# A change to a kernel

A Trainium2 kernel in raw Bass for eight cores. Each change is traced through the code before it is run; then its result is given, and at the end why.

## The inputs

From the reference program:

~~~python
kernel_name = 'mk_seq_postln_d1_jaxref_2048_64ac91'
~~~

The reference program's inputs, by name, type and shape, before any split over the cores:

~~~text
L0_attn_x: float32 [1, 8192, 2048]
L0_attn_Wq: float32 [2048, 2048]
L0_attn_Wk: float32 [2048, 2048]
L0_attn_Wv: float32 [2048, 2048]
L0_attn_Wo: float32 [2048, 2048]
L0_attn_dog_params: float32 [32, 7]
L0_attn_sinks: float32 [32]
L0_ffn_weight: float32 [2048, 2048]
L0_ffn_lora_A: float32 [8, 16, 2048]
L0_ffn_lora_B: float32 [8, 2048, 16]
L0_ffn_router_w: float32 [8, 2048]
~~~

## The kernel

This version passes the check below. Parts that the changes do not touch are left out, as marked.

~~~python
import numpy as np
import contextlib
import collections
import concourse.bass as bass
import concourse.mybir as mybir
from concourse.bass_utils import run_bass_kernel_spmd
F32 = mybir.dt.float32
BF16 = mybir.dt.bfloat16
ALU = mybir.AluOpType
ACT = mybir.ActivationFunctionType
NCORES = 8
DM = 2048
TOWN = 1024
TALL = 1536
NPAIR = 16
NI = 16
BIG = 1.0e30
HUGE = 3.0e38
EPS = 1e-5
SCALE = 64 ** -0.5
SQ2 = float(np.sqrt(2.0))
GW = 768
ENGINE_SEM = {"T": "sT", "V": "sV", "S": "sS", "G": "sG"}
DMA_RING = {"Y": [f"dY{i}" for i in range(12)], "G": [f"dG{i}" for i in range(16)]}
ALL_SEMS = list(ENGINE_SEM.values()) + DMA_RING["Y"] + DMA_RING["G"]
class Plan:
    def __init__(self):
        self.queue = {e: [] for e in "TVSGY"}
        self.value = {s: 0 for s in ALL_SEMS}
        self.waited = {e: {} for e in "TVSGY"}
        self.turn = {"Y": 0, "G": 0}
    def put(self, eng, fn, after=(), mark=False, dma=False):
        after = [t for t in after if t is not None]
        signal = None
        if dma:
            ring = DMA_RING[eng]
            sem = ring[self.turn[eng] % len(ring)]
            self.turn[eng] += 1
            if self.value[sem]:
                after.append((sem, self.value[sem]))
            self.value[sem] += 16
            signal = (sem, 16)
        elif mark:
            sem = ENGINE_SEM[eng]
            self.value[sem] += 1
            signal = (sem, 1)
        waits = []
        for s, v in after:
            if eng == "T" and s == "sT":
                continue
            if self.waited[eng].get(s, 0) < v:
                self.waited[eng][s] = v
                waits.append((s, v))
        self.queue[eng].append((fn, waits, signal))
        return (signal[0], self.value[signal[0]]) if signal else None
    def emit(self, block, sems):
        def runner(items):
            def run(eng):
                for fn, waits, signal in items:
                    for s, v in waits:
                        eng.wait_ge(sems[s], v)
                    ins = fn(eng)
                    if signal is not None:
                        ins.then_inc(sems[signal[0]], signal[1])
            return run
        block.tensor(runner(self.queue["T"]))
# ... lines 67 to 70 left out
class Feed:
    def __init__(self):
        self.work = collections.deque()
        self.debt = 0.0
    def add(self, name, gen):
        self.work.append((name, gen))
    def one(self):
        try:
            self.debt -= next(self.work[0][1])
        except StopIteration:
            self.work.popleft()
    def run(self, cols):
        self.debt += cols
        while self.work and self.debt > 0:
            self.one()
        if not self.work:
            self.debt = 0.0
    def until(self, names):
        while any(name in names for name, _ in self.work):
            self.one()
    def drain(self):
        while self.work:
            self.one()
        self.debt = 0.0
def build_program(nc):
    x_in = nc.dram_tensor("xt", [3 * 128, NI * 512], F32, kind="ExternalInput")
    xr_in = nc.dram_tensor("xr", [TOWN, DM], F32, kind="ExternalInput")
    wq_in = nc.dram_tensor("wq", [NPAIR * 128, NI * 128], F32, kind="ExternalInput")
    wk_in = nc.dram_tensor("wk", [NPAIR * 128, NI * 128], F32, kind="ExternalInput")
    wv_in = nc.dram_tensor("wv", [8 * 128, NI * 256], F32, kind="ExternalInput")
    wo_in = nc.dram_tensor("wo", [4 * 128, NI * 512], F32, kind="ExternalInput")
    wt_in = nc.dram_tensor("wt", [4 * 128, NI * 512], F32, kind="ExternalInput")
    ar_in = nc.dram_tensor("ar", [128, NI * 136], F32, kind="ExternalInput")
    bt_in = nc.dram_tensor("bt", [128, DM], F32, kind="ExternalInput")
    dog_in = nc.dram_tensor("dog", [32, 8], F32, kind="ExternalInput")
    snk_in = nc.dram_tensor("snk", [128, 32], F32, kind="ExternalInput")
    cid_in = nc.dram_tensor("cid", [32, 4], F32, kind="ExternalInput")
    y_out = nc.dram_tensor("y", [TOWN, DM], F32, kind="ExternalOutput")
    g_dram = nc.dram_tensor("gscr", [2 * 32, GW], F32, kind="Internal")
    NB = 106400
    sb = nc.alloc_sbuf_tensor("sb", [128, NB], BF16)
    sf = sb.bitcast(F32)
    NF = NB // 2
    top = [0]
    def take(n):
        off = top[0]
        top[0] += (n + 15) // 16 * 16
        assert top[0] <= NB, top[0]
        return off
    XT = [take(8192) for _ in range(3)]
    AT = take(16384)
    WO0 = take(8192)
    LATE0 = top[0]
    WK, WQ = [0, 0], [0, 0]
    WK[0], WQ[0] = take(2048), take(2048)
    WK[1], WQ[1] = take(2048), take(2048)
    WV = [take(4096) for _ in range(2)]
    LATE1 = top[0]
    KT = [take(1536) for _ in range(2)]
    QT = [take(1024) for _ in range(2)]
    VS = [take(3072) for _ in range(2)]
    PB = [[take(642) for _ in range(3)], [take(642) for _ in range(6)]]
    PT = [[take(2560) for _ in range(2)] for _ in range(2)]
    BI = [[take(2 * 642) for _ in range(2)] for _ in range(2)]
    HB = [[take(2 * 512) for _ in range(2)] for _ in range(2)]
    SX = [take(2 * 642) for _ in range(2)]
    LATE2 = top[0]
    IDB = take(128)
    NSK = take(2 * 32)
    STA = [take(2 * 8) for _ in range(4)]
    LNS = [take(2 * 32) for _ in range(8)]
    DGP = SX[1]
    SETUP = PT[0][0]
    WO = [WO0] + XT
    R1 = [WV[0], WK[0], WV[1], WK[1]] + [LATE1 + 4096 * t for t in range(4)]
    WT = [LATE1 + 16384, WO0, XT[0], XT[1]]
    ART = LATE1 + 16384 + 8192
    BTT = ART + 2176
    YB = [BTT + 2048, BTT + 4096]
    SCX = [YB[1] + 2048 + 128 * k for k in range(4)]
    SCT = [SCX[3] + 128 + 128 * k for k in range(8)]
    RTS = [SCT[7] + 128 + 128 * k for k in range(2)]
    assert LATE0 + 16384 <= LATE1 and RTS[1] + 128 <= LATE2
    def b(off, *dims, row=0, rows=128):
        return bass.AP(sb, row * NB + off, [[NB, rows]] + [list(d) for d in dims])
    def f(off, *dims, row=0, rows=128):
        return bass.AP(sf, row * NF + off // 2, [[NF, rows]] + [list(d) for d in dims])
    ctx = contextlib.ExitStack()
    psP = [ctx.enter_context(nc.psum_tensor(f"psP{i}", [128, 512], F32)) for i in range(3)]
    psT = ctx.enter_context(nc.psum_tensor("psT", [128, 1024], BF16))
    psS = [ctx.enter_context(nc.psum_tensor(f"psS{i}", [128, 1024], F32)) for i in range(2)]
    sems = {s: ctx.enter_context(nc.semaphore(s)) for s in ALL_SEMS}
    def p(t, off, *dims, row=0, rows=128):
        pitch = 1024 if t is psT or t is psS[0] or t is psS[1] else 512
        return bass.AP(t, row * pitch + off, [[pitch, rows]] + [list(d) for d in dims])
    plan = Plan()
    put = plan.put
    def load_cast(dst, src, row0, cols, width, after=(), c0=0):
        return put("G", lambda g: g.dma_start(
            out=b(dst, [1, width]),
            in_=bass.AP(src, row0 * cols + c0, [[cols, 128], [1, width]])),
            after=after, dma=True)
    wk_tok, wq_tok, wv_tok = {}, {}, {}
    wk_done, wq_done, wv_done = {}, {}, {}
    x_tok = [[None] * 4 for _ in range(3)]
    def load_wk(pr):
        wk_tok[pr] = [load_cast(WK[pr % 2] + 512 * j, wk_in, pr * 128, NI * 128, 512,
                                after=[wk_done.get(pr - 2)], c0=512 * j) for j in range(4)]
    def load_wq(pr):
        wq_tok[pr] = [load_cast(WQ[pr % 2] + 512 * j, wq_in, pr * 128, NI * 128, 512,
                                after=[wq_done.get(pr - 2)], c0=512 * j) for j in range(4)]
    def load_wv(g):
        wv_tok[g] = [load_cast(WV[g % 2] + 512 * j, wv_in, g * 128, NI * 256, 512,
                               after=[wv_done.get(g - 2)], c0=512 * j) for j in range(8)]
    def load_x(blk):
        for q in range(4):
            x_tok[blk][q] = load_cast(XT[blk] + q * 2048, x_in, blk * 128, NI * 512, 2048,
                                      c0=q * 2048)
# ... lines 189 to 195 left out
    def fill_zero(g):
        regs["zero"] = g.alloc_register("fillzero")
        return g.reg_mov(regs["zero"], 0.0)
# ... lines 199 to 202 left out
        base=0, channel_multiplier=1), after=[t_i0], mark=True)
    DST, TA, TB, GG, GH = [SETUP + 2 * GW * k for k in range(5)]
# ... lines 205 to 215 left out
    def col(k, n=1, step=1):
        return f(DGP + 2 * k, [step, n], rows=32)
    def vop(fn, *after):
        return put("V", fn, after=after, mark=True)
    def sop(fn, *after):
        return put("S", fn, after=after, mark=True)
    t_neg = vop(lambda v: v.tensor_scalar_mul(f(NSK, [1, 32]), f(NSK, [1, 32]), -1.0), t_snk)
# ... lines 223 to 231 left out
    tl = sop(lambda s: s.activation(lz, dz, ACT.Ln), t)
# ... lines 233 to 247 left out
    t_fl = vop(lambda v: v.tensor_scalar(flg, col(8), 0.0, BIG, ALU.is_equal, ALU.mult), t_cid)
    def row(off, c0=0, n=GW):
        return f(off + 2 * c0, [1, n], rows=32)
    t1 = sop(lambda s: s.activation(row(TA), row(DST), ACT.Square, bias=col(26),
                                    scale=col(24)), t_dst, t_ab)
    t1 = sop(lambda s: s.activation(row(TA), row(TA), ACT.Exp, scale=-1.0), t1)
    t2 = sop(lambda s: s.activation(row(TB), row(DST), ACT.Square, bias=col(27),
                                    scale=col(25)), t_dst, t_ab)
    t2 = sop(lambda s: s.activation(row(TB), row(TB), ACT.Exp, scale=-1.0), t2)
# ... lines 257 to 263 left out
    t_g = [put("Y", lambda y, k=k: y.dma_start(
        out=bass.AP(g_dram, k * 32 * GW, [[GW, 32], [1, GW]]), in_=row([GG, GH][k])),
        after=[t_gh], dma=True) for k in range(2)]
    t_pz = [vop(lambda v, k=k: v.memset(p(psS[k], 192 + 640, [1, 1]), 0.0)) for k in range(2)]
    bias_tok, halo_tok = {}, {}
    ttr_last, ttr_halo_last, sink_tok = {}, {}, {}
    def load_bias(pr, gate=None):
        for hh in range(2):
            h = 2 * pr + hh
            sink_tok[pr, hh] = put("S", lambda s, h=h, pr=pr, hh=hh: s.activation(
                f(BI[pr % 2][hh] + 2 * 640, [1, 1]), f(NSK + 2 * h, [1, 1]), ACT.Copy),
                after=[t_neg, ttr_last.get(pr - 2)], mark=True)
            bias_tok[pr, hh] = put("Y", lambda y, h=h, pr=pr, hh=hh: y.dma_start(
                out=f(BI[pr % 2][hh], [1, 640]),
                in_=bass.AP(g_dram, h * GW, [[1, 128], [1, 640]])),
                after=[t_g[0], ttr_last.get(pr - 2), gate], dma=True)
            halo_tok[pr, hh] = put("Y", lambda y, h=h, pr=pr, hh=hh: y.dma_start(
                out=f(HB[pr % 2][hh], [1, 512]),
                in_=bass.AP(g_dram, (32 + h) * GW, [[1, 128], [1, 512]])),
                after=[t_g[1], ttr_halo_last.get(pr - 2), gate], dma=True)
    load_bias(0)
    banks = list(psP)
    bank_free = dict.fromkeys(range(3))
    bank_ready = collections.deque(range(3))
    def next_bank():
        k = bank_ready.popleft()
        return k, banks[k]
    def release(k, tok):
        bank_free[k] = tok
        bank_ready.append(k)
        return tok
    def bank_ap(bank, *dims, rows=128):
        tens, off = bank if isinstance(bank, tuple) else (bank, 0)
        return p(tens, off, *dims, rows=rows)
    k_tok, q_tok, v_tok = {}, {}, {}
    s_last, pv_last = {}, {}
    def k_group(pr, blk):
        k, bank = next_bank()
        for i in range(NI):
            tok = put("T", lambda t, i=i: t.matmul(
                bank_ap(bank, [1, 512]), b(WK[pr % 2] + i * 128, [1, 128]),
                b(XT[blk] + i * 512, [1, 512]), start=(i == 0), stop=(i == NI - 1)),
                after=[wk_tok[pr][i // 4], x_tok[blk][i // 4], bank_free[k]], mark=(i == NI - 1))
            yield 512
        wk_done[pr] = tok
        k_tok[pr, blk] = release(k, put("S", lambda s: s.activation(
            b(KT[pr % 2] + blk * 512, [1, 512]), bank_ap(bank, [1, 512]), ACT.Copy),
            after=[tok, s_last.get(pr - 2)], mark=True))
    def q_group(pr, blk):
        k, bank = next_bank()
        for i in range(NI):
            tok = put("T", lambda t, i=i: t.matmul(
                bank_ap(bank, [1, 512]), b(WQ[pr % 2] + i * 128, [1, 128]),
                b(XT[blk + 1] + i * 512, [1, 512]), start=(i == 0), stop=(i == NI - 1)),
                after=[wq_tok[pr][i // 4], x_tok[blk + 1][i // 4], bank_free[k]],
                mark=(i == NI - 1))
            yield 512
        wq_done[pr] = tok
        q_tok[pr, blk] = release(k, put("S", lambda s: s.activation(
            b(QT[pr % 2] + blk * 512 + 127, [128, 4], [-1, 128]),
            bank_ap(bank, [128, 4], [1, 128]), ACT.Copy,
            scale=-SCALE), after=[tok, s_last.get(pr - 2)], mark=True))
    def v_group(g, tile):
        k, bank = next_bank()
        blk, part = tile // 4, tile % 4
        for i in range(NI):
            tok = put("T", lambda t, i=i: t.matmul(
                bank_ap(bank, [1, 256]), b(XT[blk] + i * 512 + part * 128, [1, 128]),
                b(WV[g % 2] + i * 256, [1, 256]), start=(i == 0), stop=(i == NI - 1)),
                after=[wv_tok[g][i // 2], x_tok[blk][i // 4], bank_free[k]], mark=(i == NI - 1))
            yield 256
        wv_done[g] = tok
        v_tok[g, tile] = release(k, put("S", lambda s: s.activation(
            b(VS[g % 2] + tile * 256, [1, 256]), bank_ap(bank, [1, 256]), ACT.Copy),
            after=[tok, pv_last.get(2 * g - 3)], mark=True))
    steps = [(pr, n, c) for pr in range(NPAIR) for n in range(2) for c in range(4)]
    s_tok, e_tok, norm_tok, tr_tok = {}, {}, {}, {}
    at_tok = {}
    def scores(u):
        pr, n, c = steps[u]
        tile = n * 4 + c
        for part in range(2):
            for hh in range(2):
                c0, w = 320 * part, 320
                s_tok[u, hh] = put("T", lambda t, hh=hh, c0=c0, w=w: t.matmul(
                    p(psS[hh], 192 + c0, [1, w]),
                    b(QT[pr % 2] + tile * 128, [1, 128], row=64 * hh, rows=64),
                    b(KT[pr % 2] + tile * 128 + c0, [1, w], row=64 * hh, rows=64),
                    start=True, stop=True, tile_position=(64 * hh, 0)),
                    after=[k_tok[pr, n], k_tok[pr, n + 1], q_tok[pr, n], t_pz[hh],
                           ttr_tok.get((u - 1, hh))], mark=(part == 1))
        s_last[pr] = s_tok[u, 1]
    def bias_min(u, hh):
        pr, n, c = steps[u]
        st = STA[u % 4]
        sx = SX[hh]
        halo = (4 - c) * 128 if n == 0 else 0
        first = None
        if halo:
            first = put("V", lambda v: v.tensor_tensor_reduce(
                out=f(sx, [1, halo]), in0=p(psS[hh], 192, [1, halo]),
                in1=f(HB[pr % 2][hh], [1, halo]), scale=1.0, scalar=HUGE,
                op0=ALU.add, op1=ALU.min, accum_out=f(st + 4 * hh, [1, 1])),
                after=[s_tok[u, hh], halo_tok[pr, hh], e_tok.get((u - 1, hh))], mark=True)
            ttr_halo_last[pr] = first
        init = f(st + 4 * hh, [1, 1]) if halo else HUGE
        ttr_last[pr] = ttr_tok[u, hh] = put("V", lambda v: v.tensor_tensor_reduce(
            out=f(sx + 2 * halo, [1, 641 - halo]), in0=p(psS[hh], 192 + halo, [1, 641 - halo]),
            in1=f(BI[pr % 2][hh] + 2 * halo, [1, 641 - halo]), scale=1.0, scalar=init,
            op0=ALU.add, op1=ALU.min, accum_out=f(st + 4 * hh + 2, [1, 1])),
            after=[s_tok[u, hh], bias_tok[pr, hh], sink_tok[pr, hh], first,
                   e_tok.get((u - 1, hh))], mark=True)
    ttr_tok = {}
    def pslot(u, hh):
        return PB[hh][u % (3, 6)[hh]]
    def by_dma(u, hh):
        return hh == 1 and 0 < steps[u][0] < 15
    def exponent(u, hh):
        st = STA[u % 4]
        e_tok[u, hh] = put("S", lambda s: s.activation(
            b(pslot(u, hh), [1, 641]), f(SX[hh], [1, 641]), ACT.Exp,
            bias=f(st + 4 * hh + 2, [1, 1]), scale=-1.0,
            accum_out=f(st + 8 + 2 * hh, [1, 1])),
            after=[ttr_tok[u, hh], tr_tok.get((u - (3, 6)[hh], hh))], mark=True)
    def normalise(u):
        st = STA[u % 4]
        rec = put("V", lambda v: v.reciprocal(f(st + 12, [1, 2]), f(st + 8, [1, 2])),
                  after=[e_tok[u, 0], e_tok[u, 1]], mark=True)
        for hh in range(2):
            pb = pslot(u, hh)
            norm_tok[u, hh] = put("V", lambda v, hh=hh, pb=pb: v.tensor_scalar_mul(
                b(pb, [1, 640]), b(pb, [1, 640]), f(st + 12 + 2 * hh, [1, 1])),
                after=[rec, e_tok[u, hh]], mark=True)
            if by_dma(u, hh):
                pr, n, c = steps[u]
                pt_tok[u, hh] = tr_tok[u, hh] = put("Y", lambda y, hh=hh, pb=pb, n=n, c=c:
                    y.dma_start_transpose(out=b(PT[n][hh] + c * 640, [128, 5], [1, 128]),
                                          in_=b(pb, [1, 640])),
                    after=[norm_tok[u, hh], pv_last.get((pr - 1, n))], dma=True)
    def transpose(u, hh):
        for k in range(5):
            tr_tok[u, hh] = put("T", lambda t, k=k: t.transpose(
                p(psT, k * 128, [1, 128]), b(pslot(u, hh) + k * 128, [1, 128]),
                b(IDB, [1, 128])), after=[norm_tok[u, hh], psT_free[0], t_id],
                mark=(k == 4))
    psT_free = [None]
    pt_tok = {}
    def unload(u, hh):
        pr, n, c = steps[u]
        dst = b(PT[n][hh] + c * 640, [1, 640])
        src = p(psT, 0, [1, 640])
        after = [tr_tok[u, hh], pv_last.get((pr - 1, n))]
        if hh == 1:
            tok = put("V", lambda v: v.tensor_copy(dst, src), after=after, mark=True)
        else:
            tok = put("S", lambda s: s.activation(dst, src, ACT.Copy), after=after, mark=True)
        pt_tok[u, hh] = psT_free[0] = tok
    def pv(pr, n):
        g = pr // 2
        u = pr * 8 + n * 4
        k, bank = next_bank()
        ready = [pt_tok[u + c, hh] for c in range(4) for hh in range(2)]
        for kb in (3, 4, 2, 5, 1, 6, 0, 7):
            c0, c1 = max(0, kb - 4), min(3, kb)
            for hh in range(2):
                tok = put("T", lambda t, hh=hh, kb=kb, c0=c0, c1=c1: t.matmul(
                    p(bank, c0 * 128, [1, (c1 - c0 + 1) * 128], row=64 * hh, rows=64),
                    b(VS[g % 2] + (n * 4 + kb) * 256 + ((2 * pr + hh) % 4) * 64, [1, 64]),
                    b(PT[n][hh] + c0 * 640 + (kb - c0) * 128, [512, c1 - c0 + 1], [1, 128]),
                    start=(kb == 3), stop=(kb == 7), tile_position=(0, 64 * hh)),
                    after=ready + [v_tok[g, n * 4 + kb], bank_free[k]], mark=(kb == 7))
        pv_last[pr, n] = tok
        if n == 1:
            pv_last[pr] = tok
        at_tok[pr, n] = release(k, put("V", lambda v: v.tensor_copy(
            b(AT + pr * 1024 + n * 512, [1, 512]), p(bank, 0, [1, 512])),
            after=[tok], mark=True))
    wo_tok, wt_tok = {}, {}
    wo_done = {}
    r_tok = {}
    ln_tok = {}
    stat_tok = {}
    def wo_mm(t, oc, i, k, bank, first, last):
        return put("T", lambda e: e.matmul(
            bank_ap(bank, [1, 512]), b(AT + i * 1024 + t * 128, [1, 128]),
            b(WO[oc] + i * 512, [1, 512]), start=first, stop=last),
            after=[wo_tok[oc][i], at_tok[i, t // 4], bank_free[k]], mark=last)
    def wo_group(t, oc, i0=0, i1=NI):
        k, bank = next_bank()
        for i in range(i0, i1):
            tok = wo_mm(t, oc, i, k, bank, i == i0, i == i1 - 1)
            yield 512
        wo_done[oc] = tok
        add_chunk(t, oc, k, bank, tok, 0, i1 == NI)
        if i1 == NI:
            left[t] -= 1
            if not left[t]:
                norm1(t)
    left = [4] * 8
    def add_chunk(t, oc, k, bank, tok, which, whole=True):
        rc = R1[t] + oc * 1024
        r = release(k, put("V", lambda v: v.tensor_tensor(
# ... lines 466 to 470 left out
        stat_tok[t] = put("V", lambda v: v.bn_stats(
            f(LNS[t] + 12 * oc, [1, 6]), f(rc, [1, 512])), after=[r], mark=True)
    def ln_scales(t, which):
        ls = LNS[t]
        a = put("V", lambda v: v.bn_aggr(f(ls + 48, [1, 2]), f(ls, [1, 24])),
                after=[stat_tok[t]], mark=True)
        e = put("V", lambda v: v.tensor_scalar_add(f(ls + 52, [1, 1]), f(ls + 50, [1, 1]), EPS),
                after=[a], mark=True)
# ... lines 479 to 483 left out
    def norm1(t):
        ls = LNS[t]
        rs = ln_scales(t, 0)
        ln_tok[t] = r_tok[t] = put("V", lambda v: v.tensor_scalar(
            f(R1[t], [1, DM]), f(R1[t], [1, DM]), f(ls + 48, [1, 1]), f(ls + 56, [1, 1]),
            ALU.subtract, ALU.mult), after=[rs, stat_tok[t]], mark=True)
        if t in (4, 5):
            y_cast(t)
    def y_cast(t):
        yb_tok[t] = put("S", lambda s: s.activation(b(YB[t % 2], [1, DM]), f(R1[t], [1, DM]),
                                                    ACT.Copy),
                        after=[ln_tok[t], yb_free[t % 2], late_tok[0]], mark=True)
    yt_tok = {}
    def y_transpose(t, half):
        for k in range(8):
            tok = put("T", lambda e, k=k: e.transpose(
# ... lines 500 to 510 left out
    def router(t):
        k, bank = next_bank()
        for i in range(NI):
            tok = put("T", lambda e, i=i: e.matmul(
                bank_ap(bank, [1, 136]), b(AT + i * 1024 + t * 128, [1, 128]),
                b(ART + i * 136, [1, 136]), start=(i == 0), stop=(i == NI - 1)),
                after=[art_tok[0], yt_tok[t], bank_free[k]], mark=(i == NI - 1))
        rs = RTS[t % 2]
        tens, off = bank if isinstance(bank, tuple) else (bank, 0)
        lg, mx, rep, mr, ex, wd = (f(rs + 16 * j, [1, 8]) for j in range(6))
        nm, dn = f(rs + 96, [1, 1]), f(rs + 98, [1, 1])
        w1 = vop(lambda v: v.tensor_copy(lg, p(tens, off, [1, 8])), tok, scx_tok.get(t - 2))
        w2 = vop(lambda v: v.max(out=mx, in_=lg), w1)
        w3 = vop(lambda v: v.tensor_copy(f(rs + 32, [1, 2]), f(rs + 16, [1, 2])), w2, t_rep[t % 2])
# ... lines 525 to 537 left out
    def scx_transpose(t):
        tok = put("T", lambda e: e.transpose(
            p(psT, 0, [1, 128]), b(SCX[t % 4], [1, 128]), b(IDB, [1, 128])),
            after=[scx_tok[t], psT_free[0], t_id], mark=True)
        scx_free[t % 4] = tok
        sct_tok[t] = psT_free[0] = put("S", lambda s: s.activation(
            b(SCT[t], [1, 128]), p(psT, 0, [1, 128]), ACT.Copy), after=[tok], mark=True)
    def ffn_main(t, oc):
        k, bank = next_bank()
# ... lines 547 to 551 left out
        return k, bank
    def ffn_low(t, oc, k, bank):
        tok = put("T", lambda e: e.matmul(
            bank_ap(bank, [1, 512]), b(SCT[t], [1, 128]), b(BTT + oc * 512, [1, 512]),
            start=False, stop=True), after=[sct_tok[t], btt_tok[0]], mark=True)
        add_chunk(t, oc, k, bank, tok, 1)
        if oc == 3:
            norm2(t)
    out_tok = []
    def norm2(t):
# ... lines 562 to 565 left out
            shift = put("V", lambda v: v.scalar_tensor_tensor(
                out=f(ls + 58, [1, 1]), in0=f(ls + 48, [1, 1]), scalar=-1.0,
                in1=f(ls + 56, [1, 1]), op0=ALU.mult, op1=ALU.mult), after=[rs], mark=True)
        for half in range(2):
# ... lines 570 to 575 left out
                tok = put("V", lambda v, half=half: v.tensor_scalar(
                    f(R1[t] + half * 2048, [1, 1024]), f(R1[t] + half * 2048, [1, 1024]),
                    f(ls + 48, [1, 1]), f(ls + 56, [1, 1]), ALU.subtract, ALU.mult),
                    after=[rs, stat_tok[t]], mark=True)
            out_tok.append(put("Y", lambda y, half=half: y.dma_start(
                out=bass.AP(y_out, t * 128 * DM + half * 1024, [[DM, 128], [1, 1024]]),
                in_=f(R1[t] + half * 2048, [1, 1024])), after=[tok], dma=True))
    feed = Feed()
    def k_or_q(kind, pr, blk):
        feed.add((kind, pr, blk), (k_group if kind == "k" else q_group)(pr, blk))
    def v_tiles(g, tiles):
        for tl in tiles:
            feed.add(("v", g, tl), v_group(g, tl))
    late_tok = [None]
    art_tok, btt_tok = [None], [None]
    t_rep = [None, None]
    def load_r(t, eng, after):
        r_tok[t] = put(eng, lambda e: e.dma_start(
            out=f(R1[t], [1, DM]),
            in_=bass.AP(xr_in, t * 128 * DM, [[DM, 128], [1, DM]])), after=after, dma=True)
    def load_wo(oc, after=()):
        wo_tok[oc] = [load_cast(WO[oc] + 512 * j, wo_in, oc * 128, NI * 512, 512, after=after,
                                c0=512 * j) for j in range(16)]
    def in_turn(*gens):
        live = list(gens)
        while live:
            for gen in list(live):
                for _ in range(4):
                    if next(gen, None) is None:
                        live.remove(gen)
                        break
            yield 0
    feed.add("start", in_turn(k_group(0, 0), k_group(1, 0)))
    v_tiles(0, range(4))
    feed.add("start", in_turn(k_group(0, 1), q_group(0, 0), k_group(1, 1)))
    feed.drain()
    def window_work(pr):
        if pr == 0:
            v_tiles(0, range(4, 8))
        k_or_q("k", pr, 2)
        k_or_q("q", pr, 1)
        if pr and pr % 2 == 0:
            v_tiles(pr // 2, range(6, 8))
        if pr + 1 < NPAIR:
            if pr:
                k_or_q("k", pr + 1, 0)
                k_or_q("k", pr + 1, 1)
            k_or_q("q", pr + 1, 0)
        if pr % 2 == 0:
            v_tiles(pr // 2, range(8, 12))
        elif pr // 2 + 1 < 8:
            v_tiles(pr // 2 + 1, range(6))
        if pr == 15:
            for t, oc in EARLY:
                feed.add(("w", t, oc), wo_group(t, oc, 0, NI - 1))
    EARLY = [(0, 0), (1, 0), (2, 0), (0, 1)]
    LATER = [(3, 0), (1, 1), (2, 1), (3, 1)]
    pending_pv = collections.deque()
    def pv_due(u):
        if pending_pv and u >= pending_pv[0][0]:
            _, pr, n = pending_pv.popleft()
            feed.until([("v", pr // 2, tl) for tl in range(4 * n, 4 * n + 8)])
            pv(pr, n)
            if pr == 15 and n == 0:
                for (t, oc), (t2, oc2) in zip(LATER, EARLY):
                    feed.add(("w", t, oc), wo_group(t, oc))
                    feed.add(("w", t2, oc2), wo_group(t2, oc2, NI - 1, NI))
                for oc in (2, 3):
                    for t in range(4):
                        feed.add(("w", t, oc), wo_group(t, oc))
    U = len(steps) - 1
    for u, (pr, n, c) in enumerate(steps):
        if n == 0 and c == 0:
            feed.until([("k", pr, 0), ("k", pr, 1), ("q", pr, 0)])
            window_work(pr)
            quota = (57344 if pr == 0 else 65536) / 8
        if n == 1 and c == 0:
            feed.until([("k", pr, 2), ("q", pr, 1)])
            if pr + 2 < NPAIR:
                load_wk(pr + 2)
                load_wq(pr + 2)
            if pr == 14:
                load_r(1, "G", [wk_done[14], wq_done[14]])
            if pr == 15:
                load_r(3, "G", [wk_done[15], wq_done[15]])
                load_wo(3, [wk_done[15], wq_done[15], wv_done[7]])
        scores(u)
        if u > 1:
            transpose(u - 2, 0)
            unload(u - 2, 0)
        bias_min(u, 0)
        bias_min(u, 1)
        feed.run(quota * 0.25)
        exponent(u, 0)
        feed.run(quota * 0.2)
        if u > 1 and not by_dma(u - 2, 1):
            transpose(u - 2, 1)
            unload(u - 2, 1)
        exponent(u, 1)
        if u:
            normalise(u - 1)
        if c == 3:
            pending_pv.append((u + (5 if by_dma(u, 1) else 3), pr, n))
        pv_due(u)
        feed.run(quota * 0.55)
        if n == 0 and c == 0 and pr + 1 < NPAIR:
            load_bias(pr + 1, x_tok[2][3] if pr == 0 else None)
        if n == 0 and c == 2 and pr % 2 == 1:
            if pr // 2 + 2 < 8:
                load_wv(pr // 2 + 2)
            if pr == 13:
                load_r(0, "G", [wv_done[6]])
            if pr == 15:
                load_r(2, "G", [wv_done[7]])
        if n == 1 and c == 3:
            if pr == 2:
                load_wo(0)
            if pr == 14:
                feed.until([("k", 15, 0), ("k", 15, 1), ("q", 15, 0)])
                load_wo(1, [wk_done[15], wv_done[7]])
                load_wo(2, [wq_done[15], wv_done[7]])
    normalise(U)
    for u in (U - 1, U):
        for hh in range(2):
            transpose(u, hh)
            unload(u, hh)
            feed.run(4096)
    pv_due(U + 3)
    late = [pv_last[15], at_tok[15, 1], e_tok[U, 0], e_tok[U, 1]]
    for t in range(4, 8):
        load_r(t, "Y", late)
# ... lines 707 to 709 left out
    late_tok[0] = at_tok[15, 1]
    for k in range(2):
        t_rep[k] = vop(lambda v, k=k: v.memset(f(RTS[k] + 32, [1, 8]), HUGE), *late)
    for i in range(4):
        banks.append((psS[i // 2], 512 * (i % 2)))
        release(3 + i, ttr_tok[U, i // 2])
    feed.drain()
    y_cast(0)
    y_cast(1)
    idx = 0
    for oc in range(4):
# ... lines 721 to 739 left out
    for oc in range(1, 4):
# ... lines 741 to 751 left out
        for oc in range(4):
            ffn_low(t, oc, *ffn_main(t, oc))
    def finish_all(y):
        ins = None
        for s in DMA_RING["Y"]:
            if plan.value[s]:
                ins = y.wait_ge(sems[s], plan.value[s])
        return ins
# ... lines 760 to 764 left out
def kernel(L0_attn_x, L0_attn_Wq, L0_attn_Wk, L0_attn_Wv, L0_attn_Wo,
# ... lines 766 to 768 left out
    x = np.asarray(L0_attn_x, dtype=f32).reshape(8192, DM)
    def cols(w, width):
        w = np.asarray(w, dtype=f32)
        n = w.shape[1] // width
        return np.ascontiguousarray(
            w.reshape(NI, 128, n, width).transpose(2, 1, 0, 3).reshape(n * 128, NI * width))
# ... lines 775 to 791 left out
    def flip(a):
        return np.ascontiguousarray(a.reshape(-1, 128, DM)[:, ::-1]).reshape(-1, DM)
# ... lines 794 to 796 left out
        halo = x[c * TOWN - 512:c * TOWN] if c else np.zeros((512, DM), f32)
# ... lines 798 to 808 left out
~~~

## The check

Each version is built for the chip and then run in the instruction-level simulator with its race detector on. The run must end, and the outputs must be finite and agree with the reference within bounds. A version can fail by a data race, a semaphore race, a deadlock, NaN or inf, wrong values, a read of memory that it has not written, or a refusal by the build. The simulator fills memory that was never written with NaN and refuses most reads of bytes that still belong to an earlier tile.

## Change 1, to the kernel above

~~~diff
--- before.py
+++ after.py
@@ -20,6 +20,8 @@
 SCALE = 64 ** -0.5
 SQ2 = float(np.sqrt(2.0))
 GW = 768
+PBN = (2, 7)
+T0, T1 = 128, 768
 ENGINE_SEM = {"T": "sT", "V": "sV", "S": "sS", "G": "sG"}
 DMA_RING = {"Y": [f"dY{i}" for i in range(12)], "G": [f"dG{i}" for i in range(16)]}
 ALL_SEMS = list(ENGINE_SEM.values()) + DMA_RING["Y"] + DMA_RING["G"]
@@ -71,27 +73,22 @@
 class Feed:
     def __init__(self):
         self.work = collections.deque()
-        self.debt = 0.0
-    def add(self, name, gen):
-        self.work.append((name, gen))
-    def one(self):
-        try:
-            self.debt -= next(self.work[0][1])
-        except StopIteration:
-            self.work.popleft()
-    def run(self, cols):
-        self.debt += cols
-        while self.work and self.debt > 0:
-            self.one()
-        if not self.work:
-            self.debt = 0.0
-    def until(self, names):
-        while any(name in names for name, _ in self.work):
-            self.one()
+        self.live = None
+    def add(self, unit):
+        self.work.append(unit)
+    def begin(self, bank=None):
+        self.live = self.work.popleft()(bank) if self.work else None
+    def run(self, cols=None):
+        while self.live is not None and (cols is None or cols > 0):
+            done = next(self.live, None)
+            if done is None:
+                self.live = None
+            elif cols is not None:
+                cols -= done
     def drain(self):
         while self.work:
-            self.one()
-        self.debt = 0.0
+            self.begin()
+            self.run()
 def build_program(nc):
     x_in = nc.dram_tensor("xt", [3 * 128, NI * 512], F32, kind="ExternalInput")
     xr_in = nc.dram_tensor("xr", [TOWN, DM], F32, kind="ExternalInput")
@@ -129,9 +126,9 @@
     KT = [take(1536) for _ in range(2)]
     QT = [take(1024) for _ in range(2)]
     VS = [take(3072) for _ in range(2)]
-    PB = [[take(642) for _ in range(3)], [take(642) for _ in range(6)]]
+    PB = [[take(642) for _ in range(PBN[0])], [take(642) for _ in range(PBN[1])]]
     PT = [[take(2560) for _ in range(2)] for _ in range(2)]
-    BI = [[take(2 * 642) for _ in range(2)] for _ in range(2)]
+    BI = [[take(2 * 640) for _ in range(2)] for _ in range(2)]
     HB = [[take(2 * 512) for _ in range(2)] for _ in range(2)]
     SX = [take(2 * 642) for _ in range(2)]
     LATE2 = top[0]
@@ -156,12 +153,13 @@
     def f(off, *dims, row=0, rows=128):
         return bass.AP(sf, row * NF + off // 2, [[NF, rows]] + [list(d) for d in dims])
     ctx = contextlib.ExitStack()
-    psP = [ctx.enter_context(nc.psum_tensor(f"psP{i}", [128, 512], F32)) for i in range(3)]
-    psT = ctx.enter_context(nc.psum_tensor("psT", [128, 1024], BF16))
-    psS = [ctx.enter_context(nc.psum_tensor(f"psS{i}", [128, 1024], F32)) for i in range(2)]
+    psP = ctx.enter_context(nc.psum_tensor("psP", [128, 512], F32))
+    psV = ctx.enter_context(nc.psum_tensor("psT", [128, 512], F32))
+    psT = psV.bitcast(BF16)
+    psS = [ctx.enter_context(nc.psum_tensor(f"psS{i}", [128, 1536], F32)) for i in range(2)]
     sems = {s: ctx.enter_context(nc.semaphore(s)) for s in ALL_SEMS}
     def p(t, off, *dims, row=0, rows=128):
-        pitch = 1024 if t is psT or t is psS[0] or t is psS[1] else 512
+        pitch = 1024 if t is psT else 1536 if t is psS[0] or t is psS[1] else 512
         return bass.AP(t, row * pitch + off, [[pitch, rows]] + [list(d) for d in dims])
     plan = Plan()
     put = plan.put
@@ -264,15 +262,11 @@
     t_g = [put("Y", lambda y, k=k: y.dma_start(
         out=bass.AP(g_dram, k * 32 * GW, [[GW, 32], [1, GW]]), in_=row([GG, GH][k])),
         after=[t_gh], dma=True) for k in range(2)]
-    t_pz = [vop(lambda v, k=k: v.memset(p(psS[k], 192 + 640, [1, 1]), 0.0)) for k in range(2)]
     bias_tok, halo_tok = {}, {}
     ttr_last, ttr_halo_last, sink_tok = {}, {}, {}
     def load_bias(pr, gate=None):
         for hh in range(2):
             h = 2 * pr + hh
-            sink_tok[pr, hh] = put("S", lambda s, h=h, pr=pr, hh=hh: s.activation(
-                f(BI[pr % 2][hh] + 2 * 640, [1, 1]), f(NSK + 2 * h, [1, 1]), ACT.Copy),
-                after=[t_neg, ttr_last.get(pr - 2)], mark=True)
             bias_tok[pr, hh] = put("Y", lambda y, h=h, pr=pr, hh=hh: y.dma_start(
                 out=f(BI[pr % 2][hh], [1, 640]),
                 in_=bass.AP(g_dram, h * GW, [[1, 128], [1, 640]])),
@@ -282,23 +276,25 @@
                 in_=bass.AP(g_dram, (32 + h) * GW, [[1, 128], [1, 512]])),
                 after=[t_g[1], ttr_halo_last.get(pr - 2), gate], dma=True)
     load_bias(0)
-    banks = list(psP)
-    bank_free = dict.fromkeys(range(3))
-    bank_ready = collections.deque(range(3))
-    def next_bank():
-        k = bank_ready.popleft()
+    banks = [(psP, 0)] + [(psS[i // 3], 512 * (i % 3)) for i in range(6)]
+    bank_free = dict.fromkeys(range(7))
+    bank_ready = collections.deque(range(7))
+    def next_bank(k=None):
+        if k is None:
+            k = bank_ready.popleft()
+        else:
+            bank_ready.remove(k)
         return k, banks[k]
     def release(k, tok):
         bank_free[k] = tok
         bank_ready.append(k)
         return tok
     def bank_ap(bank, *dims, rows=128):
-        tens, off = bank if isinstance(bank, tuple) else (bank, 0)
-        return p(tens, off, *dims, rows=rows)
+        return p(bank[0], bank[1], *dims, rows=rows)
     k_tok, q_tok, v_tok = {}, {}, {}
     s_last, pv_last = {}, {}
-    def k_group(pr, blk):
-        k, bank = next_bank()
+    def k_group(pr, blk, k=None):
+        k, bank = next_bank(k)
         for i in range(NI):
             tok = put("T", lambda t, i=i: t.matmul(
                 bank_ap(bank, [1, 512]), b(WK[pr % 2] + i * 128, [1, 128]),
@@ -309,8 +305,8 @@
         k_tok[pr, blk] = release(k, put("S", lambda s: s.activation(
             b(KT[pr % 2] + blk * 512, [1, 512]), bank_ap(bank, [1, 512]), ACT.Copy),
             after=[tok, s_last.get(pr - 2)], mark=True))
-    def q_group(pr, blk):
-        k, bank = next_bank()
+    def q_group(pr, blk, k=None):
+        k, bank = next_bank(k)
         for i in range(NI):
             tok = put("T", lambda t, i=i: t.matmul(
                 bank_ap(bank, [1, 512]), b(WQ[pr % 2] + i * 128, [1, 128]),
@@ -323,68 +319,88 @@
             b(QT[pr % 2] + blk * 512 + 127, [128, 4], [-1, 128]),
             bank_ap(bank, [128, 4], [1, 128]), ACT.Copy,
             scale=-SCALE), after=[tok, s_last.get(pr - 2)], mark=True))
-    def v_group(g, tile):
-        k, bank = next_bank()
-        blk, part = tile // 4, tile % 4
-        for i in range(NI):
-            tok = put("T", lambda t, i=i: t.matmul(
-                bank_ap(bank, [1, 256]), b(XT[blk] + i * 512 + part * 128, [1, 128]),
-                b(WV[g % 2] + i * 256, [1, 256]), start=(i == 0), stop=(i == NI - 1)),
-                after=[wv_tok[g][i // 2], x_tok[blk][i // 4], bank_free[k]], mark=(i == NI - 1))
-            yield 256
+    def v_group(g, tile, k=None):
+        k, bank = next_bank(k)
+        tens, off = bank
+        for half in range(2):
+            blk, part = (tile + half) // 4, (tile + half) % 4
+            for i in range(NI):
+                tok = put("T", lambda t, i=i, half=half, blk=blk, part=part: t.matmul(
+                    p(tens, off + 256 * half, [1, 256]),
+                    b(XT[blk] + i * 512 + part * 128, [1, 128]),
+                    b(WV[g % 2] + i * 256, [1, 256]), start=(i == 0), stop=(i == NI - 1)),
+                    after=[wv_tok[g][i // 2], x_tok[blk][i // 4], bank_free[k]],
+                    mark=(half == 1 and i == NI - 1))
+                yield 256
         wv_done[g] = tok
-        v_tok[g, tile] = release(k, put("S", lambda s: s.activation(
-            b(VS[g % 2] + tile * 256, [1, 256]), bank_ap(bank, [1, 256]), ACT.Copy),
+        v_tok[g, tile] = v_tok[g, tile + 1] = release(k, put("S", lambda s: s.activation(
+            b(VS[g % 2] + tile * 256, [1, 512]), bank_ap(bank, [1, 512]), ACT.Copy),
             after=[tok, pv_last.get(2 * g - 3)], mark=True))
     steps = [(pr, n, c) for pr in range(NPAIR) for n in range(2) for c in range(4)]
     s_tok, e_tok, norm_tok, tr_tok = {}, {}, {}, {}
     at_tok = {}
     def scores(u):
         pr, n, c = steps[u]
-        tile = n * 4 + c
-        for part in range(2):
+        free = [bank_free[k] for k in range(1, 7)]
+        after = [k_tok[pr, n], k_tok[pr, n + 1], q_tok[pr, n]]
+        for which, base, c0, w in ((0, T0, 0, 384), (0, T0, 384, 256),
+                                   (1, T1, 0, 256), (1, T1, 256, 384)):
+            tile = n * 4 + c + which
             for hh in range(2):
-                c0, w = 320 * part, 320
-                s_tok[u, hh] = put("T", lambda t, hh=hh, c0=c0, w=w: t.matmul(
-                    p(psS[hh], 192 + c0, [1, w]),
+                bank = 3 * hh + (base + c0) // 512
+                tok = put("T", lambda t, hh=hh, base=base, c0=c0, w=w, tile=tile: t.matmul(
+                    p(psS[hh], base + c0, [1, w]),
                     b(QT[pr % 2] + tile * 128, [1, 128], row=64 * hh, rows=64),
                     b(KT[pr % 2] + tile * 128 + c0, [1, w], row=64 * hh, rows=64),
                     start=True, stop=True, tile_position=(64 * hh, 0)),
-                    after=[k_tok[pr, n], k_tok[pr, n + 1], q_tok[pr, n], t_pz[hh],
-                           ttr_tok.get((u - 1, hh))], mark=(part == 1))
-        s_last[pr] = s_tok[u, 1]
+                    after=after + [free[bank]], mark=(which == 1))
+                if which == 1:
+                    s_tok[u + (c0 > 0), hh] = tok
+        s_last[pr] = s_tok[u + 1, 1]
     def bias_min(u, hh):
         pr, n, c = steps[u]
         st = STA[u % 4]
         sx = SX[hh]
+        h = 2 * pr + hh
+        base = T1 if c % 2 else T0
         halo = (4 - c) * 128 if n == 0 else 0
         first = None
+        init = f(NSK + 2 * h, [1, 1])
         if halo:
-            first = put("V", lambda v: v.tensor_tensor_reduce(
-                out=f(sx, [1, halo]), in0=p(psS[hh], 192, [1, halo]),
-                in1=f(HB[pr % 2][hh], [1, halo]), scale=1.0, scalar=HUGE,
+            first = put("V", lambda v, init=init: v.tensor_tensor_reduce(
+                out=f(sx, [1, halo]), in0=p(psS[hh], base, [1, halo]),
+                in1=f(HB[pr % 2][hh], [1, halo]), scale=1.0, scalar=init,
                 op0=ALU.add, op1=ALU.min, accum_out=f(st + 4 * hh, [1, 1])),
-                after=[s_tok[u, hh], halo_tok[pr, hh], e_tok.get((u - 1, hh))], mark=True)
+                after=[s_tok[u, hh], halo_tok[pr, hh], t_neg, e_tok.get((u - 1, hh))],
+                mark=True)
             ttr_halo_last[pr] = first
-        init = f(st + 4 * hh, [1, 1]) if halo else HUGE
-        ttr_last[pr] = ttr_tok[u, hh] = put("V", lambda v: v.tensor_tensor_reduce(
-            out=f(sx + 2 * halo, [1, 641 - halo]), in0=p(psS[hh], 192 + halo, [1, 641 - halo]),
-            in1=f(BI[pr % 2][hh] + 2 * halo, [1, 641 - halo]), scale=1.0, scalar=init,
+            init = f(st + 4 * hh, [1, 1])
+        tok = put("V", lambda v: v.tensor_tensor_reduce(
+            out=f(sx + 2 * halo, [1, 640 - halo]), in0=p(psS[hh], base + halo, [1, 640 - halo]),
+            in1=f(BI[pr % 2][hh] + 2 * halo, [1, 640 - halo]), scale=1.0, scalar=init,
             op0=ALU.add, op1=ALU.min, accum_out=f(st + 4 * hh + 2, [1, 1])),
-            after=[s_tok[u, hh], bias_tok[pr, hh], sink_tok[pr, hh], first,
-                   e_tok.get((u - 1, hh))], mark=True)
+            after=[s_tok[u, hh], bias_tok[pr, hh], first, t_neg, e_tok.get((u - 1, hh))],
+            mark=True)
+        ttr_last[pr] = ttr_tok[u, hh] = tok
+        for k in ((1, 2) if c % 2 else (0,)):
+            bank_free[1 + 3 * hh + k] = tok
     ttr_tok = {}
     def pslot(u, hh):
-        return PB[hh][u % (3, 6)[hh]]
+        return PB[hh][u % PBN[hh]]
     def by_dma(u, hh):
         return hh == 1 and 0 < steps[u][0] < 15
     def exponent(u, hh):
+        pr, n, c = steps[u]
         st = STA[u % 4]
+        if n == 0 and c == 0:
+            sink_tok[hh] = put("S", lambda s: s.activation(
+                f(SX[hh] + 2 * 640, [1, 1]), f(NSK + 2 * (2 * pr + hh), [1, 1]), ACT.Copy),
+                after=[t_neg, e_tok.get((u - 1, hh))], mark=True)
         e_tok[u, hh] = put("S", lambda s: s.activation(
             b(pslot(u, hh), [1, 641]), f(SX[hh], [1, 641]), ACT.Exp,
             bias=f(st + 4 * hh + 2, [1, 1]), scale=-1.0,
             accum_out=f(st + 8 + 2 * hh, [1, 1])),
-            after=[ttr_tok[u, hh], tr_tok.get((u - (3, 6)[hh], hh))], mark=True)
+            after=[ttr_tok[u, hh], sink_tok[hh], tr_tok.get((u - PBN[hh], hh))], mark=True)
     def normalise(u):
         st = STA[u % 4]
         rec = put("V", lambda v: v.reciprocal(f(st + 12, [1, 2]), f(st + 8, [1, 2])),
@@ -421,23 +437,22 @@
     def pv(pr, n):
         g = pr // 2
         u = pr * 8 + n * 4
-        k, bank = next_bank()
         ready = [pt_tok[u + c, hh] for c in range(4) for hh in range(2)]
         for kb in (3, 4, 2, 5, 1, 6, 0, 7):
             c0, c1 = max(0, kb - 4), min(3, kb)
             for hh in range(2):
                 tok = put("T", lambda t, hh=hh, kb=kb, c0=c0, c1=c1: t.matmul(
-                    p(bank, c0 * 128, [1, (c1 - c0 + 1) * 128], row=64 * hh, rows=64),
+                    p(psV, c0 * 128, [1, (c1 - c0 + 1) * 128], row=64 * hh, rows=64),
                     b(VS[g % 2] + (n * 4 + kb) * 256 + ((2 * pr + hh) % 4) * 64, [1, 64]),
                     b(PT[n][hh] + c0 * 640 + (kb - c0) * 128, [512, c1 - c0 + 1], [1, 128]),
                     start=(kb == 3), stop=(kb == 7), tile_position=(0, 64 * hh)),
-                    after=ready + [v_tok[g, n * 4 + kb], bank_free[k]], mark=(kb == 7))
+                    after=ready + [v_tok[g, n * 4 + kb], psT_free[0]], mark=(kb == 7))
         pv_last[pr, n] = tok
         if n == 1:
             pv_last[pr] = tok
-        at_tok[pr, n] = release(k, put("V", lambda v: v.tensor_copy(
-            b(AT + pr * 1024 + n * 512, [1, 512]), p(bank, 0, [1, 512])),
-            after=[tok], mark=True))
+        at_tok[pr, n] = psT_free[0] = put("V", lambda v: v.tensor_copy(
+            b(AT + pr * 1024 + n * 512, [1, 512]), p(psV, 0, [1, 512])),
+            after=[tok], mark=True)
     wo_tok, wt_tok = {}, {}
     wo_done = {}
     r_tok = {}
@@ -448,8 +463,8 @@
             bank_ap(bank, [1, 512]), b(AT + i * 1024 + t * 128, [1, 128]),
             b(WO[oc] + i * 512, [1, 512]), start=first, stop=last),
             after=[wo_tok[oc][i], at_tok[i, t // 4], bank_free[k]], mark=last)
-    def wo_group(t, oc, i0=0, i1=NI):
-        k, bank = next_bank()
+    def wo_group(t, oc, i0=0, i1=NI, k=None):
+        k, bank = next_bank(k)
         for i in range(i0, i1):
             tok = wo_mm(t, oc, i, k, bank, i == i0, i == i1 - 1)
             yield 512
@@ -516,7 +531,7 @@
                 b(ART + i * 136, [1, 136]), start=(i == 0), stop=(i == NI - 1)),
                 after=[art_tok[0], yt_tok[t], bank_free[k]], mark=(i == NI - 1))
         rs = RTS[t % 2]
-        tens, off = bank if isinstance(bank, tuple) else (bank, 0)
+        tens, off = bank
         lg, mx, rep, mr, ex, wd = (f(rs + 16 * j, [1, 8]) for j in range(6))
         nm, dn = f(rs + 96, [1, 1]), f(rs + 98, [1, 1])
         w1 = vop(lambda v: v.tensor_copy(lg, p(tens, off, [1, 8])), tok, scx_tok.get(t - 2))
@@ -581,11 +596,15 @@
                 out=bass.AP(y_out, t * 128 * DM + half * 1024, [[DM, 128], [1, 1024]]),
                 in_=f(R1[t] + half * 2048, [1, 1024])), after=[tok], dma=True))
     feed = Feed()
-    def k_or_q(kind, pr, blk):
-        feed.add((kind, pr, blk), (k_group if kind == "k" else q_group)(pr, blk))
-    def v_tiles(g, tiles):
+    def k_unit(pr, blk):
+        feed.add(lambda k: k_group(pr, blk, k))
+    def q_unit(pr, blk):
+        feed.add(lambda k: q_group(pr, blk, k))
+    def v_units(g, tiles):
         for tl in tiles:
-            feed.add(("v", g, tl), v_group(g, tl))
+            feed.add(lambda k, tl=tl: v_group(g, tl, k))
+    def wo_unit(t, oc, i0=0, i1=NI):
+        feed.add(lambda k: wo_group(t, oc, i0, i1, k))
     late_tok = [None]
     art_tok, btt_tok = [None], [None]
     t_rep = [None, None]
@@ -605,52 +624,51 @@
                         live.remove(gen)
                         break
             yield 0
-    feed.add("start", in_turn(k_group(0, 0), k_group(1, 0)))
-    v_tiles(0, range(4))
-    feed.add("start", in_turn(k_group(0, 1), q_group(0, 0), k_group(1, 1)))
+    feed.add(lambda k: in_turn(k_group(0, 0), k_group(1, 0)))
+    v_units(0, (0, 2))
+    feed.add(lambda k: in_turn(k_group(0, 1), q_group(0, 0), k_group(1, 1)))
     feed.drain()
+    EARLY = [(0, 0), (1, 0), (2, 0), (0, 1)]
+    LATER = [(3, 0), (1, 1), (2, 1), (3, 1)]
     def window_work(pr):
+        k_unit(pr, 2)
+        q_unit(pr, 1)
         if pr == 0:
-            v_tiles(0, range(4, 8))
-        k_or_q("k", pr, 2)
-        k_or_q("q", pr, 1)
-        if pr and pr % 2 == 0:
-            v_tiles(pr // 2, range(6, 8))
-        if pr + 1 < NPAIR:
-            if pr:
-                k_or_q("k", pr + 1, 0)
-                k_or_q("k", pr + 1, 1)
-            k_or_q("q", pr + 1, 0)
-        if pr % 2 == 0:
-            v_tiles(pr // 2, range(8, 12))
-        elif pr // 2 + 1 < 8:
-            v_tiles(pr // 2 + 1, range(6))
+            v_units(0, (4, 6))
+        elif pr % 2 == 0:
+            v_units(pr // 2, (6,))
         if pr == 15:
             for t, oc in EARLY:
-                feed.add(("w", t, oc), wo_group(t, oc, 0, NI - 1))
-    EARLY = [(0, 0), (1, 0), (2, 0), (0, 1)]
-    LATER = [(3, 0), (1, 1), (2, 1), (3, 1)]
+                wo_unit(t, oc, 0, NI - 1)
+            return
+        if pr:
+            k_unit(pr + 1, 0)
+            k_unit(pr + 1, 1)
+        q_unit(pr + 1, 0)
+        if pr % 2 == 0:
+            v_units(pr // 2, (8, 10))
+        else:
+            v_units(pr // 2 + 1, (0, 2, 4))
     pending_pv = collections.deque()
-    def pv_due(u):
-        if pending_pv and u >= pending_pv[0][0]:
+    def pv_due(m):
+        if pending_pv and m >= pending_pv[0][0]:
             _, pr, n = pending_pv.popleft()
-            feed.until([("v", pr // 2, tl) for tl in range(4 * n, 4 * n + 8)])
             pv(pr, n)
             if pr == 15 and n == 0:
                 for (t, oc), (t2, oc2) in zip(LATER, EARLY):
-                    feed.add(("w", t, oc), wo_group(t, oc))
-                    feed.add(("w", t2, oc2), wo_group(t2, oc2, NI - 1, NI))
+                    wo_unit(t, oc)
+                    wo_unit(t2, oc2, NI - 1, NI)
                 for oc in (2, 3):
                     for t in range(4):
-                        feed.add(("w", t, oc), wo_group(t, oc))
-    U = len(steps) - 1
-    for u, (pr, n, c) in enumerate(steps):
+                        wo_unit(t, oc)
+            return True
+    U = len(steps) - 2
+    for u in range(0, U + 1, 2):
+        pr, n, c = steps[u]
+        m = u // 2
         if n == 0 and c == 0:
-            feed.until([("k", pr, 0), ("k", pr, 1), ("q", pr, 0)])
             window_work(pr)
-            quota = (57344 if pr == 0 else 65536) / 8
         if n == 1 and c == 0:
-            feed.until([("k", pr, 2), ("q", pr, 1)])
             if pr + 2 < NPAIR:
                 load_wk(pr + 2)
                 load_wq(pr + 2)
@@ -660,24 +678,11 @@
                 load_r(3, "G", [wk_done[15], wq_done[15]])
                 load_wo(3, [wk_done[15], wq_done[15], wv_done[7]])
         scores(u)
-        if u > 1:
-            transpose(u - 2, 0)
-            unload(u - 2, 0)
-        bias_min(u, 0)
-        bias_min(u, 1)
-        feed.run(quota * 0.25)
-        exponent(u, 0)
-        feed.run(quota * 0.2)
-        if u > 1 and not by_dma(u - 2, 1):
-            transpose(u - 2, 1)
-            unload(u - 2, 1)
-        exponent(u, 1)
-        if u:
-            normalise(u - 1)
-        if c == 3:
-            pending_pv.append((u + (5 if by_dma(u, 1) else 3), pr, n))
-        pv_due(u)
-        feed.run(quota * 0.55)
+        for w in (u, u + 1):
+            for hh in range(2):
+                bias_min(w, hh)
+                exponent(w, hh)
+            normalise(w)
         if n == 0 and c == 0 and pr + 1 < NPAIR:
             load_bias(pr + 1, x_tok[2][3] if pr == 0 else None)
         if n == 0 and c == 2 and pr % 2 == 1:
@@ -687,20 +692,33 @@
                 load_r(0, "G", [wv_done[6]])
             if pr == 15:
                 load_r(2, "G", [wv_done[7]])
-        if n == 1 and c == 3:
+        if n == 1 and c == 2:
             if pr == 2:
                 load_wo(0)
-            if pr == 14:
-                feed.until([("k", 15, 0), ("k", 15, 1), ("q", 15, 0)])
-                load_wo(1, [wk_done[15], wv_done[7]])
-                load_wo(2, [wq_done[15], wv_done[7]])
-    normalise(U)
-    for u in (U - 1, U):
-        for hh in range(2):
-            transpose(u, hh)
-            unload(u, hh)
-            feed.run(4096)
-    pv_due(U + 3)
+        feed.begin(0)
+        feed.run()
+        feed.begin(6)
+        turns = [(w, hh) for w in (u, u + 1) for hh in range(2) if not by_dma(w, hh)]
+        share = {2: (0.45, 0.35, 0.2), 4: (0.2, 0.25, 0.25, 0.2, 0.1)}[len(turns)]
+        if c == 2:
+            pending_pv.append((m + (3 if by_dma(u, 1) else 1), pr, n))
+        late_turn = None
+        for w, hh in turns:
+            feed.run(8192 * share[turns.index((w, hh))])
+            if (w, hh) == turns[-1] and not (pending_pv and m >= pending_pv[0][0]):
+                feed.run()
+            transpose(w, hh)
+            unload(w, hh)
+        feed.run()
+        pv_due(m)
+        if n == 1 and c == 2 and pr == 14:
+            load_wo(1, [wk_done[15], wv_done[7]])
+            load_wo(2, [wq_done[15], wv_done[7]])
+    for _ in range(3):
+        feed.begin()
+        feed.run()
+    pv_due(m + 1)
+    U += 1
     late = [pv_last[15], at_tok[15, 1], e_tok[U, 0], e_tok[U, 1]]
     for t in range(4, 8):
         load_r(t, "Y", late)
@@ -710,9 +728,6 @@
     late_tok[0] = at_tok[15, 1]
     for k in range(2):
         t_rep[k] = vop(lambda v, k=k: v.memset(f(RTS[k] + 32, [1, 8]), HUGE), *late)
-    for i in range(4):
-        banks.append((psS[i // 2], 512 * (i % 2)))
-        release(3 + i, ttr_tok[U, i // 2])
     feed.drain()
     y_cast(0)
     y_cast(1)
~~~

### Trace

1. Hunks in order.
 - Constants `PBN = (2, 7)`, `T0, T1 = 128, 768`.
 - `Feed` loses debt and `until`; it gains `begin(bank)` and a single `live` generator.
 - `PB` has 2 and 7 slots; `BI` shrinks to 640 fp32.
 - PSUM becomes `psP` (one bank), `psV` with bf16 view `psT` (one bank), and two `psS` of 1536 fp32.
 - `t_pz` is gone, and the sink copy moves from `BI` to `SX[hh]` element 640.
 - `banks` has seven entries; `next_bank(k)` can take a named one.
 - `v_group` makes two tiles per bank.
 - `scores(u)` makes steps u and u+1; `bias_min` reads at T0 or T1 and frees banks.
 - `exponent` writes the sink; `pv` uses `psV` and `psT_free`.
 - The feed units, the order of units, the main loop (stride 2, `m = u // 2`), the `pending_pv` deadlines and the tail change.

2. PSUM space: 1 + 1 + 3 + 3 = 8 banks of 2 KiB per partition, which is exactly the memory. The pitches in `p` are 512 for `psP` and `psV`, 1024 for the bf16 view and 1536 for `psS`, matching the shapes. SBUF: PB stays at nine slots of 642 and BI shrinks, so nothing grows.

3. Score columns. Step u occupies 128..767 and step u+1 occupies 768..1407. The pieces are 128..511 (bank 0), 512..767 (bank 1), 768..1023 (bank 1) and 1024..1407 (bank 2); none crosses a bank. `bank = 3 * hh + (base + c0) // 512` gives 0, 1, 1, 2, plus 3 for hh=1, matching `free`. Could `bias_min(u)` read bank 1 while TensorE still writes its upper half? `s_tok[u]` is the token of the third piece, the last writer of bank 1, and matmuls complete in program order. Only bank 2 can still be in flight, and step u does not read it.

4. Freeing. Even c sets `bank_free[1 + 3*hh]`; odd c sets the next two. Bank 1 is read by both steps, and the token of the later VectorE instruction covers the earlier one, since that queue is strict FIFO. The next `scores` waits on all of these. The two heads use row tiles 0 and 64 in different banks, so the row-tile rule is kept.

5. Sink. Does `exponent` read a written SX element 640? At n=0, c=0, `put("S", ... f(SX[hh] + 2 * 640, [1, 1])` writes it, after `e_tok.get((u - 1, hh))`, and `exponent` waits on `sink_tok[hh]`. `bias_min` writes only 640 elements, so the value survives the window. The minimum now includes the sink through `init = f(NSK + 2 * h, [1, 1])`, with `t_neg` waited. DGP shares SX[1], but the setup columns named in printed lines lie near its start, and the write of SX[1] waits on `halo_tok` and `bias_tok`, which follow `t_g` and hence `t_gh`. This holds.

6. Bank 6 for feed units. `feed.begin(6)` follows both `bias_min` calls, so `bank_free[6]` is `ttr_tok[u+1, 1]` when its matmuls are put. The later `feed.run()` exhausts the generator and its `release` before the next `scores`. Bank 0 is `psP`, drained by the unbounded run. Both are removed from `bank_ready` and returned.

7. Unit deadlines with `until` gone. Each pair has 4 iterations of 2 units. pr=0: k(0,2), q(0,1) | v4, v6 | q(1,0), v8 | v10. Odd pr below 15: k, q | k, k | q, v0 | v2, v4. Even pr>0: k, q | v6, k | k, q | v8, v10. K and Q for n=1 exist before iteration 2, and those of pr+1 before the next pair. `load_wk(pr+2)` sits at iteration 2, after the last k and q users of that buffer. `load_wv` at odd pr comes after v10 of its old group. All tokens exist by the time they are read.

8. Slots of PB. `exponent(u, 0)` waits on `tr_tok` of u-2, whose transpose was put one iteration earlier. `exponent(u, 1)` waits on u-7, also put. SX is one buffer per head, and `bias_min(u+1, hh)` follows the put of `exponent(u, hh)`. STA repeats every 4 steps, and the S and V tokens in between cover that.

9. `pv` deadlines. `pending_pv.append((m + (3 if by_dma(u, 1) else 1), pr, n))` runs at c=2. For pr=0: n=0 at m=1, due at 2; n=1 at m=3, due at 4. PT[0] is next written at m=4 and PT[1] at m=6, so `pv_last[0, 0]` and `pv_last[0, 1]` exist by then.

10. pr=1: n=0, c=2 is u=10, m=5, due at 8. m=8 is u=16, that is pr=2, n=0, c=0. Does `pv(1, 0)` get put before pr=2 writes PT[0]? Within m=8 the order is: `scores(16)`; then for w=16 and 17 `bias_min`, `exponent`, `normalise(w)`; the feed; `transpose` and `unload` for (16,0) and (17,0); and last `pv_due(8)`, which puts `pv(1, 0)`.

11. `normalise(16)` puts a DMA transpose to `b(PT[n][hh] + c * 640, ...)` = PT[0][1]+0, after `[norm_tok[u, hh], pv_last.get((pr - 1, n))]`. The key is (1, 0), which is not set yet; `get` gives None and `put` filters it out. The same goes for w=17 at PT[0][1]+640. So no wait guards these writes against `pv(1, 0)`.

12. Could another wait order them? `pv(1, 0)` reads PT[0][1] from offset 0 through `b(PT[n][hh] + c0 * 640 + ...)`. It waits on `ready` (tokens of steps 8 to 11), on `v_tok` and on `psT_free[0]`, here the ScalarE unload of (17,0). None of them depends on completion of the step 16 and 17 DMAs. In the other direction, those DMAs wait on norm tokens and on old ring values, all of them put before `pv(1, 0)` exists. The Trainium skill's page on DMA says that only the full completion semaphore shows that data has landed. The write and the TensorE read are therefore unordered.

13. Head 0 at the same place: `unload(16, 0)` and `unload(17, 0)` write PT[0][0]+0 and +640 with the same missing token. `pv(1, 0)` waits on the last unload through `psT_free[0]`, so here the order is fixed and wrong: it reads pair 2's probabilities for two chunks of pair 1. That alone would give finite wrong values.

14. Is the old loop different? There `pv` was due at u+5 = 16 for u=11, and in step 16 only `normalise(15)` and `transpose(14, 0)` precede it. The new loop normalises and transposes its own pair of steps before `pv_due`, so the lag is lost. The n=1 case repeats it: m=7, due at 10, where steps 20 and 21 have already written PT[1].

15. Remaining places. `pv_due` pops one entry per m: (14,1) at 62, (15,0) at 63, (15,1) in the tail. VS is reused after `pv_last[2g-3]`, put at m=8g-6, before v0 at 8g-2. Both are sound. `add_chunk`, `ffn_main`, `norm2` and `emit` are partly left out and are not needed for the finding.

16. Weighing. The missing `pv_last[1, 0]` gives an unordered DMA write against a TensorE read in PT[0][1], and an ordered overwrite in PT[0][0]. The race detector should meet the unordered pair during m=8, well before the outputs are compared. The forecast is a data race, with wrong values behind it.

Verdict before the run: it fails with a data race (chance of passing: 3 in 100).

### Result

The version failed with a data race.

~~~text
RaceCondition: Single-core race (core 0)
READ(sb) without proper synchronization with prior op WRITE(sb) that updates dY1 to 48, but this READ only waited on dY1 >= 32. The prior op is SDMA packets on HWDGE queue of SP (qSPDynamicHW) engines 0,1,2,3,4,5,6,7,8,9,10,11,12,13,14,15 (#25 on engine 0).
Prior Instruction I-10972 :  SP DmaTransposeAnt out=[dt.bfloat16@sb_set+85264:[[106400, 128], [128, 5], [1, 128]]] in=[dt.bfloat16@sb_set+79424:[[106400, 128], [1, 640]]] tile_src_rows=16 tile_src_cols=128  update:S[dY1]+=16
Current Instruction I-919 :  PE Matmult out=[dt.float32@psT_set+32768:[[512, 64], [1, 512]]] in=[dt.bfloat16@sb_set+85648:[[106400, 128], [512, 4], [1, 128]], dt.bfloat16@sb_set+71616:[[106400, 128], [1, 64]]] start_tensor_calc=True stop_tensor_calc=False tile_size=(128, 64) tile_position=(0, 64) 
~~~

## Trying a fix

Steps 10 to 12 found it. The write at sb_set+85264 is `normalise(16)`'s transpose into PT[0][1]; it raises dY1 to 48. PE instruction I-919, reading at +384 with tile_position (0, 64), is `pv(1, 0)`, kb=3, hh=1. A repair must put each `pv` before its PT half is rewritten at m+3, both for DMA writes and for head 0's unloads; the one deadline line covers both.

~~~diff
--- before.py
+++ after.py
@@ -702,5 +702,5 @@
         share = {2: (0.45, 0.35, 0.2), 4: (0.2, 0.25, 0.25, 0.2, 0.1)}[len(turns)]
         if c == 2:
-            pending_pv.append((m + (3 if by_dma(u, 1) else 1), pr, n))
+            pending_pv.append((m + (2 if by_dma(u, 1) else 1), pr, n))
         late_turn = None
         for w, hh in turns:
~~~

For pair 1, `pv` is now put at m=7 and m=9, before PT[0] and PT[1] are rewritten at 8 and 10, so `pv_last` exists for both heads. Its V tiles and transposes have been put by then. At the end (14,1) pops at 61 and (15,0) at 62, one iteration earlier, so two output units enter m=63; their banks, weights and residuals are ready. Pairs after the first race and the partly hidden tail remain the risk. Chance of passing: 82 in 100.

The patched version passed the check.

The run confirms that the earlier deadline closes the race, in the simulator only; the patched version was not run on a chip. The patch cures the fault for transposes and unloads alike and keeps the restructured loop. It gives up one trip of slack between those DMA transposes and `pv`. The earlier pop of (15,0) and the shifted output units passed too. No printed place is left to mend.

## Why change 1 failed

The deciding rule comes from the code: `get` yields a token only once it has been made, and `put` drops a None, so a guard fetched before its reader is put orders nothing. The old loop put each `pv` ahead of the first write of the next pair into the same half. A chip would be harmed too: the transfer and the matmul have no order, and head 0 is overwritten in a fixed wrong order.

The trace in hindsight. The forecast was right, and steps 10 to 12 decided it.

Step 15 is false in "Both are sound" as to the pops. With `pv(14, 1)` popped at m=62, steps 124 and 125 have already put their unloads into PT[1], so it has the same missing token. The patched version pops it at m=61.

The ordered overwrite of step 13 is absent from the patched version, since `unload(16, 0)` then finds `pv_last[1, 0]`. No run shows its values alone. Step 5's chain from `t_g` through `t_gh` to the setup reads rested partly on left-out lines; the patched version has the same sink code, which settles it only for the simulator.

To carry over. When a loop is restructured to handle two steps per trip and guards are fetched with `.get` from tokens made later in the trip, recount in the new units whether each deferred reader is put before the next writer of its buffer, and look at the order within the trip.
